# A change to a kernel

A Trainium2 kernel in raw Bass. Each change is traced through the code before it is run; then its result is given, and at the end why.

## The inputs

From the reference program:

~~~python
kernel_name = 'mk_sandwich_d1_jaxref_r2_46a774'
_drawn_inputs = setup_inputs
def setup_inputs(seed: int=0):
    np.random.seed(seed)
    _w = jnp.asarray
    def _L0_attn_setup():
        import jax, jax.numpy as jnp
        import numpy as np
        from jax import lax
        B, T, D, H = (4, 2048, 512, 16)
        d = D // H
        key = jax.random.key(seed)
        k0, k1, k2, k3, k4 = jax.random.split(key, 5)
        s = 1.0 / np.sqrt(D)
        x = jax.random.normal(k0, (B, T, D), dtype=jnp.float32)
        Wv = jax.random.normal(k1, (D, D), dtype=jnp.float32) * s
        Wo = jax.random.normal(k2, (D, D), dtype=jnp.float32) * s
        Wg = jax.random.normal(k3, (H, D), dtype=jnp.float32) * s
        Wb = jax.random.normal(k4, (H, D), dtype=jnp.float32) * s
        return {'x': x, 'Wv': Wv, 'Wo': Wo, 'Wg': Wg, 'Wb': Wb}
    _L0_attn_in = _L0_attn_setup()
    def _L0_ffn_setup():
        import jax, jax.numpy as jnp
        import numpy as np
        LN_EPS = 0.001
        EPS = 1e-05
        QB = 128.0
        def ste_round(x):
            return x + jax.lax.stop_gradient(jnp.round(x) - x)
        key = jax.random.key(seed)
        k1, k2 = jax.random.split(key)
        x = jax.random.normal(k1, (4, 4096, 512), dtype=jnp.float32)
        weight = jax.random.normal(k2, (512, 512), dtype=jnp.float32) * 0.02
        ln_gamma = jnp.ones((512,), dtype=jnp.float32)
        ln_beta = jnp.zeros((512,), dtype=jnp.float32)
        return {'x': x, 'weight': weight, 'ln_gamma': ln_gamma, 'ln_beta': ln_beta}
    _L0_ffn_in = _L0_ffn_setup()
    _d = {'L0_attn_x': _L0_attn_in['x'], 'L0_attn_Wv': _L0_attn_in['Wv'], 'L0_attn_Wo': _L0_attn_in['Wo'], 'L0_attn_Wg': _L0_attn_in['Wg'], 'L0_attn_Wb': _L0_attn_in['Wb'], 'L0_ffn_weight': _L0_ffn_in['weight'], 'L0_ffn_ln_gamma': _L0_ffn_in['ln_gamma'], 'L0_ffn_ln_beta': _L0_ffn_in['ln_beta']}
    _x0 = _d['L0_attn_x']
    _d['L0_attn_x'] = jax.random.normal(jax.random.fold_in(jax.random.key(seed), 1), (4, 4096, 512), dtype=_x0.dtype)
    del _x0
    return _d
def setup_inputs(seed=0):
    import zlib
    import numpy as np
    out = dict(_drawn_inputs(seed))
    spreads = {'L0_ffn_ln_gamma': (1.0, 0.2), 'L0_ffn_ln_beta': (0.0, 0.1)}
    factors = {}
    for name, (base, spread) in spreads.items():
        noise = np.random.default_rng([zlib.crc32(name.encode()), seed]).standard_normal(out[name].shape)
        drawn = base * np.exp(spread * noise) if base else spread * noise
        out[name] = jnp.asarray(drawn.astype(out[name].dtype))
    for name, factor in factors.items():
        out[name] = (out[name] * factor).astype(out[name].dtype)
    return out
~~~

## The kernel

This version passes the check below. Parts that the changes do not touch are left out, as marked.

~~~python
from contextlib import ExitStack
import concourse.bass as bass
from concourse import mybir
ALU = mybir.AluOpType
ACT = mybir.ActivationFunctionType
AX_X = mybir.AxisListType.X
F32 = mybir.dt.float32
F16 = mybir.dt.float16
I32 = mybir.dt.int32
RMAX = bass.bass_isa.ReduceOp.max
RADD = bass.bass_isa.ReduceOp.add
P = 128
B, T, D, H = 4, 4096, 512, 16
HD = D // H
C = P // B
KB = D // P
NT = T // C
BODY = 8
HALF = C // 2
LN_EPS = 1e-5
FFN_LN_EPS = 1e-3
QB, Q_EPS = 128.0, 1e-5
NORM2_MIN = 1e-24
LN_SHIFT = 40
G = 4
NG = NT // G
PARTS3 = ((0, 0), (0, 1), (1, 0))
def setup(nc, io, k):
    with ExitStack() as ctx:
        def sb(name, shape, dt=F32):
            return ctx.enter_context(nc.sbuf_tensor(name, shape, dt))
        def sem(name):
            return ctx.enter_context(nc.semaphore(name))
# ... lines 34 to 48 left out
        banks = [ctx.enter_context(nc.psum_tensor(f"sbank{i}", [P, D], F32)) for i in range(2)]
# ... lines 50 to 58 left out
        def _(sp):
            for n, src in (("v", io["Wv"]), ("o", io["Wo"]), ("f", io["Wf"])):
                sp.dma_start(raw[n][:, :, :], src.rearrange("(k p) n -> p k n", p=P)).then_inc(loaded[n], 16)
            sp.dma_start(raw_g[0:H, :], io["Wb"]).then_inc(loaded["g"], 16)
            sp.dma_start(raw_g[H:2 * H, :], io["Wg"]).then_inc(loaded["g"], 16)
            sp.dma_start(gb_rows[0:KB, :], io["gamma"].rearrange("(k p) -> k p", p=P)).then_inc(loaded["rows"], 16)
            sp.dma_start(gb_rows[KB:2 * KB, :], io["beta"].rearrange("(k p) -> k p", p=P)).then_inc(loaded["rows"], 16)
            for dst, src in ((k["gamma_bc"], io["gamma"]), (k["beta_bc"], io["beta"])):
                sp.dma_start(dst[:, :], src.rearrange("(a n) -> a n", a=1).to_broadcast([P, D])).then_inc(loaded["bc"], 16)
            sp.wait_ge(loaded["bc"], 32)
# ... lines 69 to 173 left out
LAG_LOAD = 12
LAG_STATS = 11
LAG_VAR = 10
LAG_XHAT = 9
LAG_TURN = 9
LAG_NORM = 8
LAG_V = 7
LAG_GRAM = 6
LAG_OUT = -1
LAG_Y = -2
LAG_RES = -3
LAG_STATS2 = -4
LAG_Z = -5
LAG_XN = -6
LAG_MAX = -7
FIRST, LAST = -LAG_LOAD, NT - 1 - LAG_MAX
def attention(nc, io, k):
    with ExitStack() as ctx:
        def sb(name, shape, dt=F32):
            return ctx.enter_context(nc.sbuf_tensor(name, shape, dt))
        def bank(name):
            return ctx.enter_context(nc.psum_tensor(name, [P, D], F32))
        def sem(name):
            return ctx.enter_context(nc.semaphore(name))
        x_in = sb("x_in", [P, 4, D])
        x_res = sb("x_res", [P, 4, D])
# ... lines 200 to 214 left out
        g_exp = sb("g_exp", [P, 2, 2 * H])
        g_den = sb("g_den", [P, 2 * H])
        gates = sb("gates", [P, 8, 2 * H])
        gate = sb("gate", [P, 8, H])
        key = sb("key", [P, 2, D])
        key_t = sb("key_t", [P, 8, H, C])
        key_b = sb("key_b", [P, 8, D])
        b_mask = sb("b_mask", [P, 2, H, C])
        m_t = sb("m_t", [P, 2, H, C])
        sys = sb("sys", [P, 2, C, C])
        prod = sb("prod", [P, 2, HALF * HALF])
        t_t = sb("t_t", [P, 2, 2, H, C])
        rhs = sb("rhs", [P, 2, D])
        err = sb("err", [P, 2, D])
        state = sb("state", [P, 2, D])
        pred = sb("pred", [P, D])
        o_g = sb("o_g", [P, 2, D])
        ot = sb("ot", [P, 2, 2, KB, P], F16)
        y_sum = sb("y_sum", [P, 2])
        y_mean = sb("y_mean", [P, 4, 2])
        y_var = sb("y_var", [P, 2])
        y_sc = sb("y_sc", [P, 2, 4])
        y_n = sb("y_n", [P, 2, D])
        x1 = sb("x1", [P, 4, D])
        z_sum = sb("z_sum", [P, 2])
        z_mean = sb("z_mean", [P, 4, 2])
        z_var = sb("z_var", [P, 2])
        z_sc = sb("z_sc", [P, 2, 5])
        z = sb("z", [P, 2, D])
        xn_g = sb("xn_g", [P, D])
        xn = sb("xn", [P, 2, D])
        ps_xt, ps_ot, ps_v, ps_g = bank("ps_xt"), bank("ps_ot"), bank("ps_v"), bank("ps_g")
        ps_gram, ps_chain, ps_s, ps_y = bank("ps_gram"), bank("ps_chain"), bank("ps_s"), bank("ps_y")
        x_loaded = [sem(f"x_loaded{i}") for i in range(4)]
        res_loaded = [sem(f"res_loaded{i}") for i in range(4)]
        x1_stored = [sem(f"x1_stored{i}") for i in range(4)]
        gate_done = [sem(f"gate_done{i}") for i in range(8)]
        elim_prod = [sem(f"elim_prod{i}") for i in range(2)]
        elim_done = [sem(f"elim_done{i}") for i in range(2)]
        names = """first_gate ln_sums ln_mean ln_var ln_veps ln_rstd ln_scale xhat_done sq_done xt_psum xt_hi xt_lo
            ss_sum ss_done ln_done rn0_done rn_sq rn_half rn_done v_psum g_psum v_done gexp_done gden_done gates_done gate_moved
            key_done keyt_done keyb_done bmask_done gram_psum mt_done
            sys_done diag_done tt_done
            pred_psum rhs_done err_psum err_done s_psum state_done
            pred_done o_done ot_psum ot_hi ot_lo y_psum
            y_sums y_mean y_var y_veps y_rstd y_scale yn_done x1_done
            z_sums z_mean z_var z_gain z_veps z_rstd z_scale z_done z_kept xng_done xn_done max_done""".split()
        s = {n: sem(n) for n in names}
        def spread(a):
            return a.unsqueeze(2).to_broadcast([P, H, HD])
        def heads(a):
            return a.rearrange("p (h e) -> p h e", h=H)
        def on(base, step, lag):
            n = times(base, BODY, step + lag)
            return n, (step + lag) % BODY, not isinstance(n, int) or 0 <= n < NT
        def upto(count):
            return min(count, NT) if isinstance(count, int) else count
        def times(base, many, more):
            return more if base is None else base * many + more
        def wait(eng, semaphore, count):
            if not isinstance(count, int) or count > 0:
                eng.wait_ge(semaphore, count)
        def quads(base, step, lag):
            return times(base, BODY // 4, (step + lag) // 4)
        def eights(base, step, lag):
            return times(base, BODY // 8, (step + lag) // 8)
        def run(eng, step):
            turns = (NT - LAG_LOAD) // BODY
            for j in range(FIRST, BODY):
                step(None, j)
            with eng.Fori(1, turns) as base:
                for i in range(BODY):
                    step(base, i)
            for j in range(turns * BODY, LAST + 1):
                step(None, j)
        def later(l, part):
            def at(ring):
                return xt[:, ring % 4, part, :, :].rearrange("p k (b t) -> p k b t", b=B)
            return (at(l + 3)[:, :, :, C - 1:C], at(l)[:, :, :, 0:C - 1],
                    ps_xt[:, :].rearrange("p (k b t) -> p k b t", k=KB, b=B))
        block = ctx.enter_context(nc.Block())
        def rows(t, base, step, lag):
            return t[:, bass.ds(times(base, BODY * C, (step + lag) * C), C), :]
        def tile(t, ring):
            return t[:, ring, :]
        @block.sync
        def _(sp):
            def step(base, j):
                n, l, live = on(base, j, LAG_LOAD)
                if live:
                    wait(sp, s["xhat_done"], n - 3)
                    wait(sp, s["sq_done"], n - 3)
                    wait(sp, s["ln_sums"], n - 3)
                    sp.dma_start(tile(x_in, l % 4), rows(io["x"], base, j, LAG_LOAD)).then_inc(x_loaded[l % 4], 16)
                n, l, live = on(base, j, LAG_GRAM)
                if live:
                    wait(sp, s["gates_done"], n + 1)
                    sp.dma_start(gate[1:P, l, :], gates[0:P - 1, l, H:2 * H]).then_inc(s["gate_moved"], 16)
                    wait(sp, s["gate_moved"], n * 16 + 16)
                    if isinstance(n, int) and n == 0:
                        sp.wait_ge(s["first_gate"], 1)
                    sp.dma_start(gate[0:P:C, l, :], gates[C - 1:P:C, (l - 1) % 8, H:2 * H]).then_inc(gate_done[l], 16)
                n, l, live = on(base, j, 0)
                if live:
                    wait(sp, s["x1_done"], n - 3)
                    sp.dma_start(tile(x_res, l % 4), rows(io["x"], base, j, 0)).then_inc(res_loaded[l % 4], 16)
                n, l, live = on(base, j, LAG_STATS2)
                if live:
                    wait(sp, s["x1_done"], n + 1)
                    sp.dma_start(k["x1_dram"][bass.ds(n, 1), :, :].rearrange("a p d -> (a p) d"),
                                 x1[:, l % 4, :]).then_inc(x1_stored[l % 4], 16)
# ... lines 326 to 329 left out
        def _(pool):
            pool.memset(state[:, 0, :], 0.0).then_inc(s["state_done"], 1)
            pool.memset(gates[:, BODY - 1, :], 0.0).then_inc(s["first_gate"], 1)
            def step(base, j):
# ... lines 334 to 362 left out
                if live:
                    wait(pool, s["gates_done"], n + 1)
                    wait(pool, s["mt_done"], n - 1)
                    wait(pool, s["s_psum"], n - 7)
                    beta = gates[:, l, 0:H]
                    pool.tensor_tensor(b_mask[:, l % 2, :, :], spread(beta),
                                       k["neg_mask"][:, :].unsqueeze(1).to_broadcast([P, H, C]), ALU.mult).then_inc(s["bmask_done"], 1)
                    pool.tensor_tensor(heads(key_b[:, l, :]), heads(key[:, l % 2, :]), spread(beta),
                                       ALU.mult).then_inc(s["keyb_done"], 1)
                n, l, live = on(base, j, LAG_RES)
                if live:
                    wait(pool, s["y_var"], n + 1)
                    wait(pool, s["yn_done"], n - 1)
                    sc = y_sc[:, l % 2, :]
                    pool.tensor_tensor(sc[:, 2:3], y_var[:, l % 2:l % 2 + 1], k["attn_eps"][:, :], ALU.add).then_inc(s["y_veps"], 1)
                    wait(pool, s["y_veps"], n + 1)
                    pool.tensor_tensor(sc[:, 0:1], sc[:, 2:3], k["neg_half"][:, :], ALU.pow).then_inc(s["y_rstd"], 1)
                    wait(pool, s["y_rstd"], n + 1)
                    pool.tensor_tensor(sc[:, 1:2], y_mean[:, l % 4, 0:1], sc[:, 0:1], ALU.mult).then_inc(s["y_scale"], 1)
                n, l, live = on(base, j, LAG_V)
                if live:
                    wait(pool, s["rn_done"], n + 1)
                    wait(pool, s["keyt_done"], n - 1)
                    wait(pool, s["keyb_done"], n - 1)
                    pool.tensor_tensor(heads(key[:, l % 2, :]), heads(x_hat[:, l % 4, :]), spread(rn[:, l % 2, :]),
                                       ALU.mult).then_inc(s["key_done"], 1)
                n, l, live = on(base, j, LAG_Z)
                if live:
                    wait(pool, s["z_var"], n + 1)
                    wait(pool, s["z_done"], n - 1)
                    sc = z_sc[:, l % 2, :]
                    pool.tensor_tensor(sc[:, 2:3], z_var[:, l % 2:l % 2 + 1], k["z_gain"][:, :], ALU.mult).then_inc(s["z_gain"], 1)
                    wait(pool, s["z_gain"], n + 1)
                    pool.tensor_tensor(sc[:, 3:4], sc[:, 2:3], k["z_eps"][:, :], ALU.add).then_inc(s["z_veps"], 1)
                    wait(pool, s["z_veps"], n + 1)
                    pool.tensor_tensor(sc[:, 0:1], sc[:, 3:4], k["neg_half"][:, :], ALU.pow).then_inc(s["z_rstd"], 1)
                    wait(pool, s["z_rstd"], n + 1)
                    pool.tensor_tensor(sc[:, 1:2], z_mean[:, l % 4, 0:1], sc[:, 0:1], ALU.mult).then_inc(s["z_scale"], 1)
                    wait(pool, s["z_scale"], n + 1)
                    pool.tensor_copy(k["z_scale"][:, bass.ds(n * 2, 2)], sc[:, 0:2]).then_inc(s["z_kept"], 1)
                n, l, live = on(base, j, LAG_XN)
                if live:
                    wait(pool, s["z_done"], n + 1)
                    wait(pool, s["xn_done"], n)
                    pool.tensor_tensor(xn_g[:, :], z[:, l % 2, :], k["gamma_bc"][:, :], ALU.mult).then_inc(s["xng_done"], 1)
                    wait(pool, s["xng_done"], n + 1)
                    wait(pool, s["max_done"], n - 1)
                    pool.tensor_tensor(xn[:, l % 2, :], xn_g[:, :], k["beta_bc"][:, :], ALU.add).then_inc(s["xn_done"], 1)
                n, l, live = on(base, j, LAG_RES)
                if live:
                    wait(pool, s["yn_done"], n + 1)
                    pool.wait_ge(res_loaded[l % 4], quads(base, j, LAG_RES) * 16 + 16)
                    if not isinstance(n, int) or n >= 4:
                        pool.wait_ge(x1_stored[l % 4], quads(base, j, LAG_RES) * 16)
                    wait(pool, s["z_done"], n - 3)
                    pool.tensor_tensor(x1[:, l % 4, :], y_n[:, l % 2, :], x_res[:, l % 4, :], ALU.add).then_inc(s["x1_done"], 1)
                n, l, live = on(base, j, 0)
                if live:
                    wait(pool, s["err_done"], n + 1)
                    wait(pool, s["o_done"], n)
                    pool.tensor_tensor(pred[:, :], val[:, l, :], err[:, l % 2, :], ALU.subtract).then_inc(s["pred_done"], 1)
                    wait(pool, s["pred_done"], n + 1)
# ... lines 425 to 430 left out
        def _(act):
            def step(base, j):
                n, l, live = on(base, j, LAG_RES)
                if live:
                    wait(act, s["y_psum"], n + 1)
                    wait(act, s["y_sums"], n)
                    wait(act, s["y_mean"], n - 1)
                    nc.scalar.activation(unread["y", "sum"][:, :], ps_y[:, :], ACT.Copy,
                                         accum_out=y_sum[:, l % 2:l % 2 + 1]).then_inc(s["y_sums"], 1)
# ... lines 440 to 475 left out
                if live:
                    wait(act, s["ln_scale"], n + 1)
                    act.wait_ge(x_loaded[l % 4], quads(base, j, LAG_XHAT) * 16 + 16)
                    wait(act, s["xt_psum"], n - 3)
                    wait(act, s["key_done"], n - 3)
                    sc = ln_sc[:, l % 2, :]
                    nc.scalar.activation(x_hat[:, l % 4, :], x_in[:, l % 4, :], ACT.Identity,
                                         scale=sc[:, 0:1], bias=sc[:, 1:2]).then_inc(s["xhat_done"], 1)
                    wait(act, s["ss_sum"], n - 1)
                    nc.scalar.activation(x_sq[:, l % 2, :], x_in[:, l % 4, :], ACT.Square,
                                         scale=sc[:, 0:1], bias=sc[:, 1:2]).then_inc(s["sq_done"], 1)
                n, l, live = on(base, j, LAG_NORM)
                if live:
                    wait(act, s["ss_done"], n + 1)
                    wait(act, s["rn0_done"], n)
                    nc.scalar.activation(ss_ln[:, :], ss[:, l % 2, :], ACT.Ln, scale=float(2 ** LN_SHIFT)).then_inc(s["ln_done"], 1)
                    wait(act, s["ln_done"], n + 1)
                    wait(act, s["rn_done"], n - 1)
                    nc.scalar.activation(rn0[:, l % 2, :], ss_ln[:, :], ACT.Exp, scale=-0.5,
                                         bias=k["rn_bias"][:, 0:1]).then_inc(s["rn0_done"], 1)
                n, l, live = on(base, j, LAG_RES)
                if live:
                    wait(act, s["y_scale"], n + 1)
                    wait(act, s["x1_done"], n - 1)
                    sc = y_sc[:, l % 2, :]
                    nc.scalar.activation(y_n[:, l % 2, :], ps_y[:, :], ACT.Identity,
                                         scale=sc[:, 0:1], bias=sc[:, 1:2]).then_inc(s["yn_done"], 1)
                n, l, live = on(base, j, LAG_Z)
                if live:
                    wait(act, s["z_scale"], n + 1)
                    wait(act, s["xng_done"], n - 1)
                    wait(act, s["x1_done"], n + 1)
                    sc = z_sc[:, l % 2, :]
                    nc.scalar.activation(z[:, l % 2, :], x1[:, l % 4, :], ACT.Identity,
                                         scale=sc[:, 0:1], bias=sc[:, 1:2]).then_inc(s["z_done"], 1)
                n, l, live = on(base, j, LAG_V)
                if live:
                    wait(act, s["v_psum"], n + 1)
                    wait(act, s["o_done"], n - 7)
                    wait(act, s["rhs_done"], n - 7)
                    nc.scalar.activation(val[:, l, :], ps_v[:, :], ACT.Copy).then_inc(s["v_done"], 1)
                n, l, live = on(base, j, 0)
                if live:
# ... lines 519 to 549 left out
        def _(dve):
            def pair(base, j, ahead):
                q = j // 2 + ahead
                return times(base, BODY // 2, q), base is not None or 0 <= q < NT // 2, q % 2, times(base, BODY // 4, q // 2)
            def systems(base, j):
                q, live, r, _ = pair(base, j, 2)
                if live and j % 2 == 0:
                    wait(dve, s["mt_done"], q * 2 + 2)
                    wait(dve, s["tt_done"], q - 1)
                    dve.transpose(sys[:, r, :, :], m_t[:, :, :, :].rearrange("p a h i -> p i (a h)")).then_inc(s["sys_done"], 1)
            def diagonal(base, j):
                q, live, r, _ = pair(base, j, 2)
                if live and j % 2 == 0:
                    dve.wait_ge(s["sys_done"], q + 1)
                    flat = sys[:, r, :, :].rearrange("p i k -> p (i k)")
                    dve.memset(flat[:, 0:C * C:C + 1], 1.0).then_inc(s["diag_done"], 1)
            def solve(base, j, part):
                lo, hi = (1, 8) if j % 2 == 0 else (8, HALF)
                mine = range(lo + (hi - lo) * part // 3, lo + (hi - lo) * (part + 1) // 3)
                for c in mine:
                    old, young = (pair(base, j, 1), c + HALF - 1), (pair(base, j, 2), c)
                    for (q, live, r, before), c in (old, young):
                        if not live:
                            continue
                        shape = [P, C - 1 - c, c]
                        tmp = prod[:, r, 0:(C - 1 - c) * c].rearrange("p (i k) -> p i k", k=c)
                        if c == 1:
                            dve.wait_ge(s["diag_done"], q + 1)
                        else:
                            dve.wait_ge(elim_done[r], before * (C - 2) + (c - 1))
                        dve.tensor_tensor(tmp, sys[:, r, c + 1:C, c:c + 1].to_broadcast(shape),
                                          sys[:, r, c:c + 1, 0:c].to_broadcast(shape), ALU.mult).then_inc(elim_prod[r], 1)
                    for (q, live, r, before), c in (old, young):
                        if not live:
                            continue
                        dst = sys[:, r, c + 1:C, 0:c]
                        tmp = prod[:, r, 0:(C - 1 - c) * c].rearrange("p (i k) -> p i k", k=c)
                        dve.wait_ge(elim_prod[r], before * (C - 2) + c)
                        dve.tensor_tensor(dst, dst, tmp, ALU.add).then_inc(elim_done[r], 1)
            def solved(base, j):
                q, live, r, before = pair(base, j, 1)
                if live and j % 2 == 1:
                    dve.wait_ge(elim_done[r], before * (C - 2) + (C - 2))
                    wait(dve, s["err_psum"], q * 2 - 2)
                    dve.transpose(t_t[:, r, :, :, :].rearrange("p a h i -> p i (a h)"), sys[:, r, :, :]).then_inc(s["tt_done"], 1)
            def step(base, j):
                n, l, live = on(base, j, LAG_GRAM)
                if live:
                    wait(dve, s["key_done"], n + 1)
                    wait(dve, s["pred_psum"], n - 7)
                    wait(dve, s["gram_psum"], n - 7)
                    dve.transpose(key_t[:, l, :, :], heads(key[:, l % 2, :])).then_inc(s["keyt_done"], 1)
                n, l, live = on(base, j, 0)
                if live:
                    wait(dve, s["pred_psum"], n + 1)
                    wait(dve, s["v_done"], n + 1)
                    wait(dve, s["err_psum"], n - 1)
                    dve.tensor_tensor(rhs[:, l % 2, :], val[:, l, :], ps_chain[:, :], ALU.subtract).then_inc(s["rhs_done"], 1)
# ... lines 608 to 617 left out
                if k_live:
                    wait(dve, s["sq_done"], m + 1)
                    wait(dve, s["ss_done"], m)
                    dve.tensor_reduce(ss_raw[:, :], heads(x_sq[:, k_l % 2, :]), AX_X, ALU.add).then_inc(s["ss_sum"], 1)
                if live:
                    wait(dve, s["rn_sq"], n + 1)
# ... lines 624 to 626 left out
                if k_live:
                    wait(dve, s["ss_sum"], m + 1)
                    wait(dve, s["ln_done"], m - 1)
                    wait(dve, s["rn_half"], m - 1)
                    dve.tensor_scalar(ss[:, k_l % 2, :], ss_raw[:, :], NORM2_MIN, None, ALU.max).then_inc(s["ss_done"], 1)
                if live:
                    wait(dve, s["rn_half"], n + 1)
                    wait(dve, s["key_done"], n - 1)
                    dve.scalar_tensor_tensor(out=rn[:, l % 2, :], in0=t[:, 1, :], scalar=1.5, in1=y,
                                             op0=ALU.add, op1=ALU.mult).then_inc(s["rn_done"], 1)
                solve(base, j, 1)
                o, o_l, o_live = on(base, j, LAG_OUT)
                if o_live:
                    wait(dve, s["ot_hi"], o + 1)
                    wait(dve, s["y_psum"], o - 1)
                    dve.tensor_tensor(ot[:, o_l % 2, 1, :, :].rearrange("p k t -> p (k t)"), ps_ot[:, :],
                                      ot[:, o_l % 2, 0, :, :].rearrange("p k t -> p (k t)"), ALU.subtract).then_inc(s["ot_lo"], 1)
                n, l, live = on(base, j, LAG_TURN)
                if live:
                    wait(dve, s["xt_hi"], n + 1)
                    wait(dve, s["g_psum"], n - 3)
                    (last_hi, most_hi, src), (last, most, _) = later(l, 0), later(l, 1)
                    dve.tensor_tensor(last, src[:, :, :, 0:1], last_hi, ALU.subtract)
                    dve.tensor_tensor(most, src[:, :, :, 1:C], most_hi, ALU.subtract).then_inc(s["xt_lo"], 1)
                n, l, live = on(base, j, LAG_V)
                if live:
                    wait(dve, s["gexp_done"], n + 1)
                    wait(dve, s["gates_done"], n)
                    dve.tensor_scalar(g_den[:, :], g_exp[:, l % 2, :], 1.0, None, ALU.add).then_inc(s["gden_done"], 1)
                m, m_l, m_live = on(base, j, LAG_GRAM)
                if m_live:
                    wait(dve, s["gram_psum"], m + 1)
                    wait(dve, s["bmask_done"], m + 1)
                    wait(dve, s["sys_done"], times(base, BODY // 2, (j + LAG_GRAM) // 2))
                    flat = m_t[:, m_l % 2, :, :].rearrange("p h i -> p (h i)")
                    dve.tensor_tensor(flat, ps_gram[:, :], b_mask[:, m_l % 2, :, :].rearrange("p h i -> p (h i)"),
                                      ALU.mult).then_inc(s["mt_done"], 1)
                if live:
                    wait(dve, s["gden_done"], n + 1)
                    wait(dve, gate_done[(l + 1) % 8], eights(base, j, LAG_V + 1) * 16)
                    wait(dve, s["keyb_done"], n - 7)
                    wait(dve, s["o_done"], n - 7)
                    dve.reciprocal(gates[:, l, :], g_den[:, :]).then_inc(s["gates_done"], 1)
                solve(base, j, 2)
                n, l, live = on(base, j, LAG_MAX)
                if live:
                    wait(dve, s["xn_done"], n + 1)
                    dve.tensor_reduce(k["row_max"][:, bass.ds(n, 1)], xn[:, l % 2, :], AX_X, ALU.max,
                                      apply_absolute_value=True).then_inc(s["max_done"], 1)
                solved(base, j)
            run(dve, step)
        @block.tensor
        def _(pe):
            def blocks():
                for h in range(H):
                    for b in range(B):
                        yield h, slice(C * b, C * b + C), slice(HD * h, HD * h + HD)
            def chain_ready(base, j):
                n, l, live = on(base, j, 0)
                if live:
                    wait(pe, s["state_done"], n + 1)
                    wait(pe, s["keyt_done"], n + 1)
            def error_ready(base, j):
                n, l, live = on(base, j, 0)
                if live:
                    wait(pe, s["tt_done"], times(base, BODY // 2, j // 2 + 1))
                    wait(pe, s["rhs_done"], n + 1)
            def gram_ready(base, j):
                n, l, live = on(base, j, LAG_GRAM)
                if live:
                    wait(pe, s["mt_done"], n)
                    wait(pe, s["keyt_done"], n + 1)
            def update_ready(base, j):
                n, l, live = on(base, j, 0)
                if live:
                    wait(pe, s["keyb_done"], n + 1)
                    wait(pe, s["err_done"], n + 1)
            def project(out, lhs, weights, steps):
                for i in steps:
                    kb, (a, w) = i // 3, PARTS3[i % 3]
                    last = pe.matmul(out, lhs[:, a, kb, :], weights[:, w, kb, :], start=(i == 0), stop=(i == 3 * KB - 1))
                return last
            WHOLE = 3 * KB
            PART = WHOLE // 2
            def step(base, j):
# ... lines 712 to 727 left out
                if live:
                    for h, q, e in blocks():
                        last = pe.matmul(ps_gram[q, e], key_t[q, l, h, :], key_t[q, l, h, :], start=True, stop=True)
                    last.then_inc(s["gram_psum"], 1)
                if v_live:
                    project(ps_v[:, :], xt[:, v_l % 4], k["wv"], range(PART, WHOLE - 1))
                error_ready(base, j)
                if v_live:
                    project(ps_v[:, :], xt[:, v_l % 4], k["wv"], range(WHOLE - 1, WHOLE)).then_inc(s["v_psum"], 1)
                n, l, live = on(base, j, 0)
                if live:
# ... lines 739 to 744 left out
                    wait(pe, s["o_done"], n + 1)
                    for kb in range(KB):
                        last = pe.transpose(ps_ot[:, P * kb:P * kb + P], o_g[:, l % 2, P * kb:P * kb + P], k["ident"][:, :])
                    last.then_inc(s["ot_psum"], 1)
                n, l, live = on(base, j, LAG_TURN)
                if live:
                    wait(pe, s["xt_lo"], n)
                    wait(pe, s["xhat_done"], n + 1)
                    for kb in range(KB):
                        last = pe.transpose(ps_xt[:, P * kb:P * kb + P], x_hat[:, l % 4, P * kb:P * kb + P], k["ident"][:, :])
                    last.then_inc(s["xt_psum"], 1)
                if v_live:
                    wait(pe, s["gexp_done"], v)
                    project(ps_g[:, 0:2 * H], xt[:, v_l % 4], k["wgb"], range(WHOLE)).then_inc(s["g_psum"], 1)
                y, y_l, y_live = on(base, j, LAG_Y)
                if y_live:
                    wait(pe, s["yn_done"], y)
                    wait(pe, s["ot_lo"], y + 1)
                    project(ps_y[:, :], ot[:, y_l % 2], k["wo"], range(PART - 1))
                update_ready(base, j)
                if y_live:
                    project(ps_y[:, :], ot[:, y_l % 2], k["wo"], range(PART - 1, PART))
                n, l, live = on(base, j, 0)
# ... lines 768 to 772 left out
                if y_live:
                    project(ps_y[:, :], ot[:, y_l % 2], k["wo"], range(PART, WHOLE - 1))
                    chain_ready(base, j + 1)
                    project(ps_y[:, :], ot[:, y_l % 2], k["wo"], range(WHOLE - 1, WHOLE)).then_inc(s["y_psum"], 1)
            run(pe, step)
FLAG_LOAD = 5
FLAG_Z = 3
FLAG_T = 2
FLAG_CLIP = 1
FBODY = 8
def feed_forward(nc, io, k):
    with ExitStack() as ctx:
        def sb(name, shape, dt=F32):
            return ctx.enter_context(nc.sbuf_tensor(name, shape, dt))
        def sem(name):
            return ctx.enter_context(nc.semaphore(name))
# ... lines 789 to 797 left out
        x1 = sb("f_x1", [P, FBODY, G, D])
        sc = sb("f_sc", [P, 2, G, 2])
# ... lines 800 to 810 left out
        ps_z = [ctx.enter_context(nc.psum_tensor(f"ps_z{i}", [P, G * P], F32)) for i in range(KB)]
        ps_f = [ctx.enter_context(nc.psum_tensor(f"ps_f{i}", [P, D], F32)) for i in range(G)]
# ... lines 813 to 817 left out
        def run(eng, step):
            for j in range(-FLAG_LOAD, FBODY):
                step(None, j)
            with eng.Fori(1, NG // FBODY - 1) as base:
                for i in range(FBODY):
                    step(base, i)
            for j in range(NG - FBODY, NG + 1):
                step(None, j)
        def on(base, step, lag):
            g = step + lag if base is None else base * FBODY + (step + lag)
            return g, (step + lag) % FBODY, not isinstance(g, int) or 0 <= g < NG
        def wait(eng, semaphore, count):
            if not isinstance(count, int) or count > 0:
                eng.wait_ge(semaphore, count)
# ... lines 832 to 834 left out
            def step(base, j):
                g, r, live = on(base, j, FLAG_LOAD)
                if live:
                    wait(sp, s["f_res"], (g - (FBODY - 1)) * G)
                    sp.dma_start(x1[:, r, :, :], k["x1_dram"][bass.ds(g * G, G), :, :].rearrange("g p d -> p g d"))\
                      .then_inc(loaded[r], 16)
                g, r, live = on(base, j, -1)
                if live:
                    sp.wait_ge(s["f_res"], g * G + G)
                    for b in range(B):
                        dst = io["out"][b, bass.ds(g * G * C, G * C), :].rearrange("(g t) d -> t g d", g=G)
                        sp.dma_start(dst, res[C * b:C * b + C, r % 2, :, :]).then_inc(stored[r % 2], 16)
# ... lines 847 to 875 left out
            def step(base, j):
                half(base, j, -1, 1)
                half(base, j, 0, 0)
# ... lines 879 to 882 left out
            def inputs(base, j, blocks):
                g, r, live = on(base, j, FLAG_T)
                for kb in blocks if live else ():
                    act.wait_ge(s["f_zt"], g * KB + (kb + 1))
                    if kb == 0:
                        wait(act, s["f_clip"], g)
                    nc.scalar.activation(u[:, kb, :], ps_z[kb][:, :], ACT.Identity, scale=gb[:, kb:kb + 1],
                                         bias=gb[:, KB + kb:KB + kb + 1]).then_inc(s["f_u"], 1)
            def outputs(base, j, lag, q):
                g, r, live = on(base, j, lag)
                for i in (2 * q, 2 * q + 1) if live else ():
                    if i == 2 * q:
                        act.wait_ge(s["f_ysc"], g * 2 + (q + 1))
                    wait(act, s["f_res"], (g - 1) * G + (i + 1))
                    nc.scalar.activation(yn[:, i, :], ps_f[i][:, :], ACT.Identity, scale=ysc[:, r % 2, i, 0:1],
                                         bias=ysc[:, r % 2, i, 1:2]).then_inc(s["f_yn"], 1)
            def step(base, j):
                outputs(base, j, -1, 1)
                g, r, live = on(base, j, FLAG_CLIP)
                if live:
                    act.wait_ge(s["f_clip"], g + 1)
                    wait(act, s["f_y"], (g - 1) * G)
                    nc.scalar.activation(xq[:, r % 2, 0, :, :], uc[:, :, :], ACT.Copy).then_inc(s["f_hi"], 1)
                inputs(base, j, (0, 1))
                outputs(base, j, 0, 0)
                inputs(base, j, (2, 3))
# ... lines 909 to 911 left out
            dve.tensor_reduce(top[:, :], k["row_max"][:, :], AX_X, ALU.max).then_inc(s["f_rowtop"], 1)
# ... lines 913 to 925 left out
            def sums(base, j, lag, i):
                g, r, live = on(base, j, lag)
                if live:
                    dve.wait_ge(s["f_y"], g * G + (i + 1))
                    wait(dve, s["f_ysc"], g * 2 - 2)
                    wait(dve, s["f_stats"], (g - 1) * G + (i + 1))
                    dve.bn_stats(raw[:, i, :], ps_f[i][:, :]).then_inc(s["f_sums"], 1)
            def summed(base, j, lag, i):
                g, r, live = on(base, j, lag)
                if live:
                    dve.wait_ge(s["f_sums"], g * G + (i + 1))
            def stats(base, j, lag, i):
                g, r, live = on(base, j, lag)
                if live:
                    dve.bn_aggr(mv[:, r % 2, i, :], raw[:, i, :]).then_inc(s["f_stats"], 1)
            def norm(base, j, tiles):
                g, r, live = on(base, j, FLAG_Z)
                for i in tiles if live else ():
                    if i == 0:
                        dve.wait_ge(loaded[r], (g - r) * (16 // FBODY) + 16)
                        wait(dve, s["f_zt"], (g - 1) * KB)
                        dve.wait_ge(s["f_sc"], g + 1)
                    dve.tensor_scalar(z[:, r % 2, i, :], x1[:, r, i, :], sc[:, r % 2, i, 0:1], sc[:, r % 2, i, 1:2],
                                      ALU.mult, ALU.add).then_inc(s["f_z"], 1)
            def step(base, j):
                sums(base, j, -1, 3)
                summed(base, j, -1, 3)
                g, r, live = on(base, j, FLAG_Z)
                if live:
                    wait(dve, s["f_z"], (g - 1) * G)
                    dve.tensor_copy(sc[:, r % 2, :, :].rearrange("p g c -> p (g c)"),
                                    k["z_scale"][:, bass.ds(g * (2 * G), 2 * G)]).then_inc(s["f_sc"], 1)
                stats(base, j, -1, 2)
                stats(base, j, -1, 3)
                g, r, live = on(base, j, FLAG_CLIP)
                if live:
                    dve.wait_ge(s["f_u"], g * KB + KB)
                    wait(dve, s["f_lo"], g)
                    wait(dve, s["f_hi"], g)
                    dve.tensor_scalar(uc[:, :, :], u[:, :, :], QB - Q_EPS, -(QB - Q_EPS), ALU.min, ALU.max).then_inc(s["f_clip"], 1)
                sums(base, j, 0, 0)
                norm(base, j, (0, 1, 2))
                sums(base, j, 0, 1)
                summed(base, j, 0, 1)
                norm(base, j, (3,))
                stats(base, j, 0, 0)
                stats(base, j, 0, 1)
                if live:
                    dve.wait_ge(s["f_hi"], g + 1)
                    wait(dve, s["f_y"], (g - 1) * G)
                    dve.tensor_tensor(xq[:, r % 2, 1, :, :], uc[:, :, :], xq[:, r % 2, 0, :, :], ALU.subtract).then_inc(s["f_lo"], 1)
                sums(base, j, 0, 2)
# ... lines 978 to 980 left out
            def turn(base, j, kb):
                g, r, live = on(base, j, FLAG_T)
                if live:
                    if kb == 0:
                        pe.wait_ge(s["f_z"], g * G + G)
                    wait(pe, s["f_u"], (g - 1) * KB + (kb + 1))
                    for i in range(G):
                        last = pe.transpose(ps_z[kb][:, P * i:P * i + P], z[:, r % 2, i, P * kb:P * kb + P], k["ident"][:, :])
                    last.then_inc(s["f_zt"], 1)
            def step(base, j):
                g, r, live = on(base, j, 0)
                for i in range(G):
                    if live:
                        if i == 0:
                            pe.wait_ge(s["f_lo"], g + 1)
                        wait(pe, s["f_yn"], (g - 1) * G + (i + 1))
                        for m in range(2 * KB):
                            kb, a = m // 2, m % 2
                            last = pe.matmul(ps_f[i][:, :], xq[:, r % 2, a, kb, P * i:P * i + P], k["wq"][:, kb, :],
                                             start=(m == 0), stop=(m == 2 * KB - 1))
                        last.then_inc(s["f_y"], 1)
                    turn(base, j, i)
            run(pe, step)
def build(nc, x, Wv, Wo, Wg, Wb, Wf, gamma, beta, out):
    io = dict(x=x, Wv=Wv, Wo=Wo, Wg=Wg, Wb=Wb, Wf=Wf, gamma=gamma, beta=beta, out=out)
    with ExitStack() as ctx:
        def sb(name, shape, dt=F32):
            return ctx.enter_context(nc.sbuf_tensor(name, shape, dt))
        k = dict(
# ... lines 1010 to 1017 left out
            row_max=sb("row_max", [P, NT]),
            x1_dram=nc.dram_tensor("x1_scratch", (NT, P, D), F32).ap(),
# ... lines 1020 to 1023 left out
_INS = ["L0_attn_x", "L0_attn_Wv", "L0_attn_Wo", "L0_attn_Wg", "L0_attn_Wb", "L0_ffn_weight", "L0_ffn_ln_gamma", "L0_ffn_ln_beta"]
def kernel(**inputs):
# ... lines 1026 to 1031 left out
    for name in _INS:
        a = _np.ascontiguousarray(inputs[name])
        arrays[f"in_{name}"] = a
        args.append(nc.dram_tensor(f"in_{name}", a.shape, _mybir.dt.from_np(a.dtype), kind="ExternalInput").ap())
    out = nc.dram_tensor("out_0", (B, T, D), F32, kind="ExternalOutput").ap()
# ... lines 1037 to 1040 left out
~~~

## The check

Each version is built for the chip and then run in the instruction-level simulator with its race detector on. The run must end, and the outputs must be finite and agree with the reference within bounds. A version can fail by a data race, a semaphore race, a deadlock, NaN or inf, wrong values, a read of memory that it has not written, or a refusal by the build. The simulator fills memory that was never written with NaN and refuses most reads of bytes that still belong to an earlier tile.

## Change 1, to the kernel above

~~~diff
--- before.py
+++ after.py
@@ -222,7 +222,6 @@
         b_mask = sb("b_mask", [P, 2, H, C])
         m_t = sb("m_t", [P, 2, H, C])
         sys = sb("sys", [P, 2, C, C])
-        prod = sb("prod", [P, 2, HALF * HALF])
         t_t = sb("t_t", [P, 2, 2, H, C])
         rhs = sb("rhs", [P, 2, D])
         err = sb("err", [P, 2, D])
@@ -234,7 +233,7 @@
         y_mean = sb("y_mean", [P, 4, 2])
         y_var = sb("y_var", [P, 2])
         y_sc = sb("y_sc", [P, 2, 4])
-        y_n = sb("y_n", [P, 2, D])
+        x_shift = sb("x_shift", [P, 2, D])
         x1 = sb("x1", [P, 4, D])
         z_sum = sb("z_sum", [P, 2])
         z_mean = sb("z_mean", [P, 4, 2])
@@ -245,6 +244,8 @@
         xn = sb("xn", [P, 2, D])
         ps_xt, ps_ot, ps_v, ps_g = bank("ps_xt"), bank("ps_ot"), bank("ps_v"), bank("ps_g")
         ps_gram, ps_chain, ps_s, ps_y = bank("ps_gram"), bank("ps_chain"), bank("ps_s"), bank("ps_y")
+        most = (HALF - 1) * HALF
+        prod = ps_g[:, 2 * H:2 * H + 2 * most].rearrange("p (r n) -> p r n", r=2)
         x_loaded = [sem(f"x_loaded{i}") for i in range(4)]
         res_loaded = [sem(f"res_loaded{i}") for i in range(4)]
         x1_stored = [sem(f"x1_stored{i}") for i in range(4)]
@@ -257,7 +258,7 @@
             sys_done diag_done tt_done
             pred_psum rhs_done err_psum err_done s_psum state_done
             pred_done o_done ot_psum ot_hi ot_lo y_psum
-            y_sums y_mean y_var y_veps y_rstd y_scale yn_done x1_done
+            y_sums y_mean y_var y_veps y_rstd y_scale shift_done x1_done
             z_sums z_mean z_var z_gain z_veps z_rstd z_scale z_done z_kept xng_done xn_done max_done""".split()
         s = {n: sem(n) for n in names}
         def spread(a):
@@ -372,7 +373,7 @@
                 n, l, live = on(base, j, LAG_RES)
                 if live:
                     wait(pool, s["y_var"], n + 1)
-                    wait(pool, s["yn_done"], n - 1)
+                    wait(pool, s["x1_done"], n - 1)
                     sc = y_sc[:, l % 2, :]
                     pool.tensor_tensor(sc[:, 2:3], y_var[:, l % 2:l % 2 + 1], k["attn_eps"][:, :], ALU.add).then_inc(s["y_veps"], 1)
                     wait(pool, s["y_veps"], n + 1)
@@ -408,14 +409,6 @@
                     wait(pool, s["xng_done"], n + 1)
                     wait(pool, s["max_done"], n - 1)
                     pool.tensor_tensor(xn[:, l % 2, :], xn_g[:, :], k["beta_bc"][:, :], ALU.add).then_inc(s["xn_done"], 1)
-                n, l, live = on(base, j, LAG_RES)
-                if live:
-                    wait(pool, s["yn_done"], n + 1)
-                    pool.wait_ge(res_loaded[l % 4], quads(base, j, LAG_RES) * 16 + 16)
-                    if not isinstance(n, int) or n >= 4:
-                        pool.wait_ge(x1_stored[l % 4], quads(base, j, LAG_RES) * 16)
-                    wait(pool, s["z_done"], n - 3)
-                    pool.tensor_tensor(x1[:, l % 4, :], y_n[:, l % 2, :], x_res[:, l % 4, :], ALU.add).then_inc(s["x1_done"], 1)
                 n, l, live = on(base, j, 0)
                 if live:
                     wait(pool, s["err_done"], n + 1)
@@ -495,11 +488,11 @@
                                          bias=k["rn_bias"][:, 0:1]).then_inc(s["rn0_done"], 1)
                 n, l, live = on(base, j, LAG_RES)
                 if live:
+                    act.wait_ge(res_loaded[l % 4], quads(base, j, LAG_RES) * 16 + 16)
+                    wait(act, s["x1_done"], n - 1)
                     wait(act, s["y_scale"], n + 1)
-                    wait(act, s["x1_done"], n - 1)
-                    sc = y_sc[:, l % 2, :]
-                    nc.scalar.activation(y_n[:, l % 2, :], ps_y[:, :], ACT.Identity,
-                                         scale=sc[:, 0:1], bias=sc[:, 1:2]).then_inc(s["yn_done"], 1)
+                    nc.scalar.activation(x_shift[:, l % 2, :], x_res[:, l % 4, :], ACT.Identity,
+                                         bias=y_sc[:, l % 2, 1:2]).then_inc(s["shift_done"], 1)
                 n, l, live = on(base, j, LAG_Z)
                 if live:
                     wait(act, s["z_scale"], n + 1)
@@ -593,12 +586,6 @@
                     wait(dve, s["err_psum"], q * 2 - 2)
                     dve.transpose(t_t[:, r, :, :, :].rearrange("p a h i -> p i (a h)"), sys[:, r, :, :]).then_inc(s["tt_done"], 1)
             def step(base, j):
-                n, l, live = on(base, j, LAG_GRAM)
-                if live:
-                    wait(dve, s["key_done"], n + 1)
-                    wait(dve, s["pred_psum"], n - 7)
-                    wait(dve, s["gram_psum"], n - 7)
-                    dve.transpose(key_t[:, l, :, :], heads(key[:, l % 2, :])).then_inc(s["keyt_done"], 1)
                 n, l, live = on(base, j, 0)
                 if live:
                     wait(dve, s["pred_psum"], n + 1)
@@ -634,7 +621,20 @@
                     wait(dve, s["key_done"], n - 1)
                     dve.scalar_tensor_tensor(out=rn[:, l % 2, :], in0=t[:, 1, :], scalar=1.5, in1=y,
                                              op0=ALU.add, op1=ALU.mult).then_inc(s["rn_done"], 1)
+                n, l, live = on(base, j, LAG_RES)
+                if live:
+                    wait(dve, s["z_done"], n - 3)
+                    if not isinstance(n, int) or n >= 4:
+                        dve.wait_ge(x1_stored[l % 4], quads(base, j, LAG_RES) * 16)
+                    wait(dve, s["shift_done"], n + 1)
+                    dve.scalar_tensor_tensor(out=x1[:, l % 4, :], in0=ps_y[:, :], scalar=y_sc[:, l % 2, 0:1], in1=x_shift[:, l % 2, :],
+                                             op0=ALU.mult, op1=ALU.add).then_inc(s["x1_done"], 1)
                 solve(base, j, 1)
+                n, l, live = on(base, j, LAG_MAX)
+                if live:
+                    wait(dve, s["xn_done"], n + 1)
+                    dve.tensor_reduce(k["row_max"][:, bass.ds(n, 1)], xn[:, l % 2, :], AX_X, ALU.max,
+                                      apply_absolute_value=True).then_inc(s["max_done"], 1)
                 o, o_l, o_live = on(base, j, LAG_OUT)
                 if o_live:
                     wait(dve, s["ot_hi"], o + 1)
@@ -648,6 +648,12 @@
                     (last_hi, most_hi, src), (last, most, _) = later(l, 0), later(l, 1)
                     dve.tensor_tensor(last, src[:, :, :, 0:1], last_hi, ALU.subtract)
                     dve.tensor_tensor(most, src[:, :, :, 1:C], most_hi, ALU.subtract).then_inc(s["xt_lo"], 1)
+                n, l, live = on(base, j, LAG_V)
+                if live:
+                    wait(dve, s["key_done"], n + 1)
+                    wait(dve, s["pred_psum"], n - 7)
+                    wait(dve, s["gram_psum"], n - 7)
+                    dve.transpose(key_t[:, l, :, :], heads(key[:, l % 2, :])).then_inc(s["keyt_done"], 1)
                 n, l, live = on(base, j, LAG_V)
                 if live:
                     wait(dve, s["gexp_done"], n + 1)
@@ -668,11 +674,6 @@
                     wait(dve, s["o_done"], n - 7)
                     dve.reciprocal(gates[:, l, :], g_den[:, :]).then_inc(s["gates_done"], 1)
                 solve(base, j, 2)
-                n, l, live = on(base, j, LAG_MAX)
-                if live:
-                    wait(dve, s["xn_done"], n + 1)
-                    dve.tensor_reduce(k["row_max"][:, bass.ds(n, 1)], xn[:, l % 2, :], AX_X, ALU.max,
-                                      apply_absolute_value=True).then_inc(s["max_done"], 1)
                 solved(base, j)
             run(dve, step)
         @block.tensor
@@ -758,7 +759,7 @@
                     project(ps_g[:, 0:2 * H], xt[:, v_l % 4], k["wgb"], range(WHOLE)).then_inc(s["g_psum"], 1)
                 y, y_l, y_live = on(base, j, LAG_Y)
                 if y_live:
-                    wait(pe, s["yn_done"], y)
+                    wait(pe, s["x1_done"], y)
                     wait(pe, s["ot_lo"], y + 1)
                     project(ps_y[:, :], ot[:, y_l % 2], k["wo"], range(PART - 1))
                 update_ready(base, j)
~~~

### Trace

1. Hunks in order.
- `prod` leaves SBUF (`[P, 2, HALF * HALF]`).
- `y_n` is replaced by `x_shift`, same shape.
- `prod` becomes a view of `ps_g` from column `2 * H`, with `most = (HALF - 1) * HALF`.
- Semaphore `yn_done` becomes `shift_done`.
- Pool's `y_sc` guard becomes `x1_done, n - 1`; Pool's `x1` block goes, with its waits on `yn_done`, `res_loaded`, `x1_stored` and `z_done`.
- ACT writes `x_shift` from `x_res` instead of `y_n` from `ps_y`.
- DVE's `key_t` transpose moves from the step head (LAG_GRAM) to after `xt_lo` (LAG_V).
- DVE gains the `x1` instruction before `solve(base, j, 1)`; the `row_max` reduce moves to after that solve.
- PE's wait before `ps_y` becomes `x1_done, y`.

2. Size of `prod`. With C=32 and HALF=16, `most` = 240 and the slice is columns 32 to 32+480 = 512, so the 2 KiB bank is exactly filled. Does any product overrun? The length is `(C - 1 - c) * c`: c=15 gives 16*15 = 240, c=16 gives 15*16 = 240, c=30 gives 30. All fit. PE writes columns 0:32 for the gates, so no bytes overlap.

3. Operand rules. The product has two SBUF inputs and a fp32 PSUM output on DVE, which is legal. The add has `dst` in SBUF and `tmp` in PSUM, one PSUM input. The new `x1` instruction has `ps_y` in PSUM, `x_shift` in SBUF and a `[P, 1]` scalar, also one PSUM tensor. The outer name `most` is used when the view is made; `step` binds its own local `most` later, which does not alter the view.

4. Values of x1. Formerly y*rstd + shift, then + x. Now ACT makes x + `y_sc[...,1:2]`, and DVE makes `ps_y`*`y_sc[...,0:1]` + that. The result is the same apart from rounding. The sign of the shift entry is whatever the previous `bias=sc[:, 1:2]` took, so it carries over.

5. Slots of `x_shift` and `y_sc`. For n=5, slot 1 was last used by n=3. ACT waits `x1_done` >= 4, which counts x1 of chunks 0..3, and x1 is the reader. Pool waits the same count before rewriting `y_sc`; ACT's reading of column 1 precedes `shift_done`, which DVE awaited before x1. `x_res` slot reuse for n waits `x1_done, n - 3`: chunk n-4 is consumed, through the same chain. These close.

6. `x1` slots. For n=4 DVE waits `z_done` >= 1 and `x1_stored[0]` >= 16 (`quads` = 1). The store of chunk 0 is complete. The removed Pool waits have counterparts on DVE and ACT, `res_loaded` on ACT.

7. Is `ps_y` safe? PE at step j handles y=j-2 and waits `x1_done` >= j-2, so x1 of chunk j-3 has read the bank. ACT's sum read of the chunk precedes its later shift through `y_scale`. On the readable side, `shift_done` follows `y_scale`, which follows `y_psum`. Ordered.

8. `key_t` move. At step j, n=j+7. `key_done` >= j+8 comes from Pool at the same step, which needs `rn_done` >= j+8, set by DVE at step j-1. `pred_psum` >= j and `gram_psum` >= j free the slot of chunk n-8. At the first trip, j=-7, n=0, nothing earlier is needed. PE's `gram_ready` at step j wants `keyt_done` >= j+7, given at step j-1. Pool's `keyt_done, n - 1` concerns two chunks back. No cycle appears.

9. Could the DVE x1 wait close a cycle? DVE step j needs ACT's shift of chunk j-3, which needs Pool's `y_scale` and so `y_psum` >= j-2, which PE gives at the end of step j-1. That step's `chain_ready(base, j)` needs `state_done` >= j+1 and `keyt_done` >= j+1, both independent of x1 of chunk j-3. The moved reduce at step j reads chunk j-7, whose `xn` Pool made at step j-1. No deadlock is seen; the omitted parts of `step` are not judged.

10. Reuse inside `prod`. The mult for c>1 waits `elim_done[r]` at `before * 30 + (c - 1)`, so the earlier add has read `tmp`; the add waits `elim_prod[r]`. For c=1, the `diag_done` wait follows, in the DVE chain, `solved` of the earlier pair on r, which waited for its last elimination. DVE's own accesses are ordered.

11. What orders DVE's use of this bank against PE and ACT? PE writes it by `wait(pe, s["gexp_done"], v)` then `project(ps_g[:, 0:2 * H], ...)`. That wait only says ACT read the previous gates. The Trainium skill's PSUM page says two engines on one bank and 32-partition quadrant at once collide even at disjoint columns, and asks for guards by bank rather than address. Both sides here span all 128 partitions of the bank.

12. Follow a middle step, j=16. PE's gate projection is preceded by `error_ready`, which waits `rhs_done` >= 17, so it follows DVE's solve work of step 15. DVE then goes on in step 16: x1, whose wait leads back to `y_psum` >= 14 from PE step 15, then `solve(base, 16, 1)`. For even j, part 1 is c = 3, 4 (young) and 18, 19 (old), each writing and reading `prod`, hence the `ps_g` bank. The first later DVE waits that concern the gates are `g_psum, n - 3` with n=25, meaning >= 22, and `gexp_done` >= 24; both stand after this solve. The `g_psum` increment of chunk 23 is PE's step 16. So nothing before the solve waits for PE's write, and nothing in `gexp_done, v` makes PE wait for the solve.

13. Could another edge separate them? PE in step 16 waits `o_done`, `xt_lo` >= 25 (DVE step 15) and `xhat_done` >= 26. None follows solve part 1 of step 16. PE waits `x1_done` only after the projection, and x1 precedes the solve. The pair is unordered. ACT's read of the gates, the source of `gexp_done`, has the same relation to DVE's products: DVE waits for it only after `solve` part 1.

14. Weighing. The x1 rewrite and the moved transpose appear ordered, and byte ranges in `ps_g` are disjoint, so values need not go wrong. The bank is nevertheless shared without order by PE writes, ACT reads and DVE products in every steady step. The forecast is a PSUM bank conflict between `project(ps_g...)` and the elimination products; the remaining doubt is whether the detector treats disjoint columns as a conflict.

Verdict before the run: it fails with a data race (chance of passing: 30 in 100).

### Result

The version failed with a data race.

~~~text
PsumBankConflict: PSUM bank conflict (core 0): DVE WRITE(ps_g) and the earlier PE WRITE(ps_g) both use PSUM bank 3, partitions 0-31, and nothing orders them: the earlier instruction is PE instruction #346 and engine DVE is only synchronized with PE instructions through #257.
Prior Instruction I-9014 :  PE Matmult out=[dt.float32@ps_g_set:[[512, 128], [1, 32]]] in=[dt.float16@wgb_set+64:[[256, 128], [1, 32]], dt.float16@xt_set+3840:[[4096, 128], [1, 128]]] start_tensor_calc=False stop_tensor_calc=False tile_size=(128, 128) tile_position=(0, 0) 
Current Instruction I-4937 : DVE TensorTensor wait:S[diag_done]>=1 out=[dt.float32@ps_g_set+32:[[512, 128], [1, 30]]] in=[dt.float32@sys_set+65:[[2048, 128], [32, 30]], dt.float32@sys_set+32:[[2048, 128], [0, 30], [1, 1]]] op=AluOpType.mult  update:S[elim_prod0]++1
~~~

## Trying a fix

Steps 11 to 13 found it. The message gives PE instruction #346 (`wgb_set`, columns 0:32) against DVE's `c == 1` product, waiting `diag_done` >= 1, at column 32 of `ps_g`, bank 3; DVE is synchronized only through #257. PE must follow `solve` part 1.

~~~diff
--- before.py
+++ after.py
@@ -757,4 +757,7 @@
                 if v_live:
                     wait(pe, s["gexp_done"], v)
+                    ahead = j // 2 + 2
+                    if base is not None or ahead >= 0:
+                        pe.wait_ge(elim_done[ahead % 2], times(base, BODY // 4, ahead // 2) * (C - 2) + (4 if j % 2 == 0 else 12))
                     project(ps_g[:, 0:2 * H], xt[:, v_l % 4], k["wgb"], range(WHOLE)).then_inc(s["g_psum"], 1)
                 y, y_l, y_live = on(base, j, LAG_Y)
~~~

PE now writes the gates after the young pair's last add of `solve` part 1, c = 4 or 12. DVE already waits `gexp_done` before part 2, so PE's write and ACT's read fall between the parts. The young pair is live at every gate step from j = -4. DVE's earlier waits appear independent of that projection. A cycle through left-out lines, or another fault in the late steps, remains possible. Chance of passing: 83 in 100.

The patched version passed the check.

The run confirms the wait on `elim_done`: the detector reports no further conflict in `ps_g` (the patched version was not run on a chip). It cures the fault: the gate projection now follows `solve` part 1, and DVE's `gexp_done` wait before part 2 closes the other side. It gives up the projection's overlap with parts 0 and 1 and keeps the whole change. That ACT's gate read waits `g_psum` is likely; its lines are left out, as are the definition of `v`, which sets the gate steps, and the call of `solve` part 0.

## Why change 1 failed

The rule that decides it is in the Trainium skill's PSUM page: two engines need an order per bank and 32-partition quadrant, not per address. Before the change `prod` lay in SBUF, and the printed lines that use it are DVE's. The bank `ps_g` then had no DVE products in it for `gexp_done` to order.

A chip would be harmed if the two overlapped: the page measures TensorE against VectorE writes at disjoint columns as `PSUM_COLLISION`, with VectorE writes mostly dropped.

The trace in hindsight. The forecast was right; steps 11 to 13 decided it. The worked instance differs from the reported one: step 12 took step 16 with `c` = 3, 4, 18 and 19, while the message names the product that waits `diag_done`, `c == 1`. Step 12's counts hold on recount: `g_psum` >= 22, `gexp_done` >= 24, `y_psum` >= 14. The chunk number 23 of the gate projection rests on the left-out definition of `v`, and `rn_done` at step j-1 in step 8 rests on a left-out lag. Step 14's doubt whether disjoint columns count is settled: they do. Step 14 also infers from the disjoint byte ranges that values need not go wrong; for a chip that inference fails, because a collision can drop VectorE writes at columns that TensorE does not write. The patched version keeps the x1 rewrite, the moved `key_t` transpose and `prod` in `ps_g`, so its run does not contradict the closures of steps 4 to 10.

To carry over. When scratch moves from SBUF into the free columns of a PSUM bank, look for an order between its accesses and every other engine's use of that bank and quadrant; disjoint columns give none.
